# Group phase of the pairwise-MLP layer: the hidden-activation ring, the arena layout of the rings, and the matmul order of the product stage

A Trainium2 kernel in raw Bass, reviewed for correctness before it was run.

## The reference

~~~python
import numpy as np
import jax
import jax.numpy as jnp
def _softmax(x, axis=-1):
    return jax.nn.softmax(x, axis=axis)
def _gelu(x):
    return jax.nn.gelu(x, approximate=True)
def _silu(x):
    return jax.nn.silu(x)
def _sigmoid(x):
    return jax.nn.sigmoid(x)
def _layernorm(x, axis=-1, eps=1e-05):
    m = jnp.mean(x, axis=axis, keepdims=True)
    v = jnp.var(x, axis=axis, keepdims=True)
    return (x - m) / jnp.sqrt(v + eps)
def _scatter_add(tgt, idx, src, axis=0):
    return tgt.at[idx].add(src)
def _segment_sum(src, seg, n):
    return jax.ops.segment_sum(src, seg, n)
kernel_name = 'mk_adj_preln_d4_adj_r2_ebcba3'
def setup_inputs(seed: int=0):
    np.random.seed(seed)
    _w = jnp.asarray
    def _rec_inputs():
        import jax
        import jax.numpy as jnp
        _gk = jax.random.key(seed)
        x = -0.0002928 + 1 * jax.random.normal(jax.random.fold_in(_gk, 1), (64, 128, 128), jnp.float32)
        _w = (1.0 + jnp.arange(128, dtype=jnp.float32)) ** (-0.5)
        _w = _w / _w.mean()
        _pij = jnp.clip(0.125 * _w[:, None] * _w[None, :], 0.0, 1.0)
        _a = jax.random.uniform(jax.random.fold_in(_gk, 2), (64, 128, 128)) < _pij
        _a = jnp.logical_or(_a, jnp.swapaxes(_a, -1, -2))
        _a = jnp.logical_or(_a, jnp.eye(128, dtype=bool))
        _af = _a.astype(jnp.float32)
        _af = _af * jax.random.uniform(jax.random.fold_in(_gk, 3), (64, 128, 128), jnp.float32, 0.05, 1)
        adj = _af
        _nm = jnp.ones((64, 128), dtype=bool)
        nodemask = _nm
        return (x, adj, nodemask)
    x, adj, nodemask = _rec_inputs()
    def _L0_gnn_setup():
        import jax, jax.numpy as jnp
        import numpy as np
        NFEAT, NHID = (128, 128)
        key = jax.random.key(seed)
        k1, k2, k3, k4 = jax.random.split(key, 4)
        x = jax.random.normal(k1, (32, 512, NFEAT), dtype=jnp.float32)
        adj = jax.random.uniform(k2, (32, 512, 512), dtype=jnp.float32)
        bound = 1.0 / np.sqrt(NHID)
        W = jax.random.uniform(k3, (NFEAT, NHID), dtype=jnp.float32, minval=-bound, maxval=bound)
        b = jax.random.uniform(k4, (NHID,), dtype=jnp.float32, minval=-bound, maxval=bound)
        return {'x': x, 'adj': adj, 'W': W, 'b': b}
    _L0_gnn_all = _L0_gnn_setup()
    _L0_gnn_in = {k: v for k, v in _L0_gnn_all.items() if k in ('W', 'b')}
    del _L0_gnn_all
    def _L1_gnn_setup():
        import jax, jax.numpy as jnp
        import numpy as np
        B, S, H, HID = (1, 512, 128, 128)
        LN_EPS = 1e-05
        def _layernorm(y, gamma, beta):
            mu = jnp.mean(y, axis=-1, keepdims=True)
            var = jnp.mean(jnp.square(y - mu), axis=-1, keepdims=True)
            return (y - mu) * jax.lax.rsqrt(var + LN_EPS) * gamma + beta
        key = jax.random.key(seed)
        ks = jax.random.split(key, 8)
        x = jax.random.normal(ks[0], (B, S, H), dtype=jnp.float32)
        adj = jax.random.uniform(ks[1], (B, S, S), dtype=jnp.float32)
        W1 = jax.random.normal(ks[2], (2 * H, HID), dtype=jnp.float32) / np.sqrt(2 * H)
        b1 = jnp.zeros((HID,), dtype=jnp.float32)
        W2 = jax.random.normal(ks[3], (HID, HID), dtype=jnp.float32) / np.sqrt(HID)
        b2 = jnp.zeros((HID,), dtype=jnp.float32)
        gamma = jnp.ones((HID,), dtype=jnp.float32)
        beta = jnp.zeros((HID,), dtype=jnp.float32)
        return {'x': x, 'adj': adj, 'W1': W1, 'b1': b1, 'W2': W2, 'b2': b2, 'gamma': gamma, 'beta': beta}
    _L1_gnn_all = _L1_gnn_setup()
    _L1_gnn_in = {k: v for k, v in _L1_gnn_all.items() if k in ('W1', 'b1', 'W2', 'b2', 'gamma', 'beta')}
    del _L1_gnn_all
    def _L2_gnn_setup():
        import jax, jax.numpy as jnp
        import numpy as np
        BS, N, D_IN, D_OUT = (8, 1024, 128, 128)
        key = jax.random.key(seed)
        k1, k2, k3, k4 = jax.random.split(key, 4)
        x = jax.random.normal(k1, (BS, N, D_IN), dtype=jnp.float32)
        adj = jax.random.uniform(k2, (BS, N, N), dtype=jnp.float32)
        theta = jax.random.normal(k3, (D_IN, D_OUT), dtype=jnp.float32) * (1.0 / np.sqrt(D_OUT))
        bias = jax.random.normal(k4, (D_OUT,), dtype=jnp.float32) * (1.0 / np.sqrt(D_OUT))
        return {'x': x, 'adj': adj, 'theta': theta, 'bias': bias}
    _L2_gnn_all = _L2_gnn_setup()
    _L2_gnn_in = {k: v for k, v in _L2_gnn_all.items() if k in ('theta', 'bias')}
    del _L2_gnn_all
    def _L3_gnn_setup():
        import jax, jax.numpy as jnp
        import numpy as np
        B, N, F, H = (16, 512, 128, 128)
        key = jax.random.key(seed)
        k1, k2, k3, k4, k5 = jax.random.split(key, 5)
        x = jax.random.normal(k1, (B, N, F), dtype=jnp.float32)
        adjacency = (jax.random.uniform(k2, (B, N, N)) < 0.05).astype(jnp.float32)
        node_mask = jax.random.uniform(k3, (B, N)) < 0.9
        W1 = jax.random.normal(k4, (F, H), dtype=jnp.float32) / np.sqrt(F)
        b1 = jnp.zeros((H,), dtype=jnp.float32)
        W2 = jax.random.normal(k5, (H, F), dtype=jnp.float32) / np.sqrt(H)
        b2 = jnp.zeros((F,), dtype=jnp.float32)
        eps = jnp.zeros((1,), dtype=jnp.float32)
        return {'x': x, 'adjacency': adjacency, 'node_mask': node_mask, 'W1': W1, 'b1': b1, 'W2': W2, 'b2': b2, 'eps': eps}
    _L3_gnn_all = _L3_gnn_setup()
    _L3_gnn_in = {k: v for k, v in _L3_gnn_all.items() if k in ('W1', 'b1', 'W2', 'b2', 'eps')}
    del _L3_gnn_all
    return {'x': x, 'adj': adj, 'nodemask': nodemask, 'L0_gnn_W': _L0_gnn_in['W'], 'L0_gnn_b': _L0_gnn_in['b'], 'L1_gnn_W1': _L1_gnn_in['W1'], 'L1_gnn_b1': _L1_gnn_in['b1'], 'L1_gnn_W2': _L1_gnn_in['W2'], 'L1_gnn_b2': _L1_gnn_in['b2'], 'L1_gnn_gamma': _L1_gnn_in['gamma'], 'L1_gnn_beta': _L1_gnn_in['beta'], 'L2_gnn_theta': _L2_gnn_in['theta'], 'L2_gnn_bias': _L2_gnn_in['bias'], 'L3_gnn_W1': _L3_gnn_in['W1'], 'L3_gnn_b1': _L3_gnn_in['b1'], 'L3_gnn_W2': _L3_gnn_in['W2'], 'L3_gnn_b2': _L3_gnn_in['b2'], 'L3_gnn_eps': _L3_gnn_in['eps']}
def reference(x, adj, nodemask, L0_gnn_W, L0_gnn_b, L1_gnn_W1, L1_gnn_b1, L1_gnn_W2, L1_gnn_b2, L1_gnn_gamma, L1_gnn_beta, L2_gnn_theta, L2_gnn_bias, L3_gnn_W1, L3_gnn_b1, L3_gnn_W2, L3_gnn_b2, L3_gnn_eps):
    import jax
    import jax.numpy as jnp
    def _L0_gnn_ref(x, adj, W, b):
        import jax, jax.numpy as jnp
        import numpy as np
        NFEAT, NHID = (128, 128)
        support = jnp.einsum('bnf,fh->bnh', x, W)
        out = jnp.einsum('bnm,bmh->bnh', adj, support) + b
        return jax.nn.relu(out)
    def _L1_gnn_ref(x, adj, W1, b1, W2, b2, gamma, beta):
        import jax, jax.numpy as jnp
        import numpy as np
        B, S, H, HID = (1, 512, 128, 128)
        LN_EPS = 1e-05
        def _layernorm(y, gamma, beta):
            mu = jnp.mean(y, axis=-1, keepdims=True)
            var = jnp.mean(jnp.square(y - mu), axis=-1, keepdims=True)
            return (y - mu) * jax.lax.rsqrt(var + LN_EPS) * gamma + beta
        hi = jnp.einsum('bsh,hk->bsk', x, W1[:H])
        hj = jnp.einsum('bsh,hk->bsk', x, W1[H:])
        h = jax.nn.relu(hi[:, :, None, :] + hj[:, None, :, :] + b1)
        y = jnp.einsum('bijk,kl->bijl', h, W2) + b2
        y = _layernorm(y, gamma, beta)
        out = jnp.einsum('bij,bijh->bih', adj, y)
        return out
    def _L2_gnn_ref(x, adj, theta, bias):
        import jax, jax.numpy as jnp
        import numpy as np
        BS, N, D_IN, D_OUT = (8, 1024, 128, 128)
        n = adj.shape[1]
        adj = adj + jnp.eye(n, dtype=adj.dtype)
        deg = jnp.sum(adj, axis=2)
        d_inv_sqrt = 1.0 / jnp.sqrt(deg)
        adj_norm = adj * d_inv_sqrt[:, :, None] * d_inv_sqrt[:, None, :]
        support = jnp.einsum('bni,io->bno', x, theta)
        out = jnp.einsum('bnm,bmo->bno', adj_norm, support) + bias
        return out
    def _L3_gnn_ref(x, adjacency, node_mask, W1, b1, W2, b2, eps):
        import jax, jax.numpy as jnp
        import numpy as np
        B, N, F, H = (16, 512, 128, 128)
        x_agg = jnp.einsum('bnf,bnm->bmf', x, adjacency)
        h = (1.0 + eps) * x + x_agg
        y = jnp.maximum(h @ W1 + b1, 0.0) @ W2 + b2
        return jnp.where(node_mask[..., None], y, jnp.zeros((), dtype=y.dtype))
    h = jnp.maximum(_layernorm(x, axis=-1), 0.0)
    x = x + _L0_gnn_ref(h, adj, L0_gnn_W, L0_gnn_b)
    h = jnp.maximum(_layernorm(x, axis=-1), 0.0)
    x = x + _L1_gnn_ref(h, adj, L1_gnn_W1, L1_gnn_b1, L1_gnn_W2, L1_gnn_b2, L1_gnn_gamma, L1_gnn_beta)
    h = jnp.maximum(_layernorm(x, axis=-1), 0.0)
    x = x + _L2_gnn_ref(h, adj, L2_gnn_theta, L2_gnn_bias)
    h = jnp.maximum(_layernorm(x, axis=-1), 0.0)
    x = x + _L3_gnn_ref(h, adj, nodemask, L3_gnn_W1, L3_gnn_b1, L3_gnn_W2, L3_gnn_b2, L3_gnn_eps)
    return x
_drawn_inputs = setup_inputs
def setup_inputs(seed=0):
    import zlib
    import numpy as np
    out = dict(_drawn_inputs(seed))
    spreads = {'L1_gnn_b1': (0.0, 0.1),
     'L1_gnn_b2': (0.0, 0.1),
     'L1_gnn_gamma': (1.0, 0.2),
     'L1_gnn_beta': (0.0, 0.1),
     'L3_gnn_b1': (0.0, 2.0),
     'L3_gnn_b2': (0.0, 0.8)}
    factors = {'L0_gnn_b': 4.085, 'L2_gnn_bias': 8.0}
    for name, (base, spread) in spreads.items():
        noise = np.random.default_rng([zlib.crc32(name.encode()), seed]).standard_normal(out[name].shape)
        drawn = base * np.exp(spread * noise) if base else spread * noise
        out[name] = jnp.asarray(drawn.astype(out[name].dtype))
    for name, factor in factors.items():
        out[name] = (out[name] * factor).astype(out[name].dtype)
    return out
~~~

## The kernel before

This version passed the check below.

~~~python
from contextlib import ExitStack
import concourse.bass as bass
from concourse import mybir
F32 = mybir.dt.float32
BF16 = mybir.dt.bfloat16
F16 = mybir.dt.float16
U8 = mybir.dt.uint8
ALU = mybir.AluOpType
ACT = mybir.ActivationFunctionType
AX = mybir.AxisListType
P = 128
GRAPHS = 64
EPS = 1e-5
NB = 4
CW = NB * P
SLOTS = 4
ROUNDS = GRAPHS // (NB * SLOTS)
CHUNKS = GRAPHS // NB
UG = 8
GW = UG * P
GROUPS = GRAPHS * P // UG
RING = 4
ZRING = 3
BODY = RING * ZRING
HEAD = GROUPS % BODY
ITERS = (GROUPS - HEAD) // BODY
assert HEAD == RING
GPG = P // UG
QUAD = 4
QUADS = P // QUAD
PARTS = 3
DVE_UNITS = 1
ACT_UNITS = UG - DVE_UNITS
SZ = 64.0
SW = 64.0
def gnn_stack(nc, x, adj, nodemask, w0, b0, w1, b1, w2, b2, gamma, beta, theta, bias2,
              w31, b31, w32, b32, eps3, out):
    a_scratch = nc.dram_tensor("a_scratch", [GRAPHS, PARTS, P, P], BF16, kind="Internal").ap()
    with ExitStack() as ctx:
        def sb(name, shape, dt=F32):
            return ctx.enter_context(nc.sbuf_tensor(name, shape, dt))
        def sem(name):
            return ctx.enter_context(nc.semaphore(name))
        X = sb("X", [P, GRAPHS * P])
        ADJT = sb("ADJT", [P, GRAPHS * P])
        NAT = sb("NAT", [P, GRAPHS * P])
        BT = sb("BT", [P, GRAPHS * P])
        S = sb("S", [P, GRAPHS])
        DINV = sb("DINV", [P, GRAPHS])
        DSQ = sb("DSQ", [P, GRAPHS])
        MASK = sb("MASK", [P, GRAPHS])
        W0 = sb("W0", [P, P]); W1A = sb("W1A", [P, P]); W1B = sb("W1B", [P, P]); W2 = sb("W2", [P, P])
        W2C = sb("W2C", [P, P])
        NW2C = sb("NW2C", [P, P])
        TH = sb("TH", [P, P]); W31 = sb("W31", [P, P]); W32 = sb("W32", [P, P])
        B0R = sb("B0R", [P, P]); B2R = sb("B2R", [P, P]); BETAR = sb("BETAR", [P, P])
        BIAS2R = sb("BIAS2R", [P, P]); B32R = sb("B32R", [P, P])
        B2C = sb("B2C", [P, P])
        B1 = sb("B1", [P, 1]); NB1 = sb("NB1", [P, 1]); B31 = sb("B31", [P, 1])
        GAM = sb("GAM", [P, 1]); E3 = sb("E3", [P, 1]); E3P1 = sb("E3P1", [P, 1]); EPSC = sb("EPSC", [P, 1])
        MEANS = sb("MEANS", [P, 4])
        IDENT = sb("IDENT", [P, P])
        GAMS = sb("GAMS", [P, 1])
        DIAGE = sb("DIAGE", [P, P])
        NHALF = sb("NHALF", [P, UG])
        MRAW = sb("MRAW", [GRAPHS, P], U8); MROW = sb("MROW", [GRAPHS, P])
        SEL = sb("SEL", [P, QUADS, P], BF16)
        RINGS = 4 * SLOTS * CW
        assert (ZRING + RING) * GW <= RINGS
        ARENA = sb("ARENA", [P, RINGS + SLOTS * CW + SLOTS * CW * PARTS // 2])
        def share(first, words, dt=F32):
            t = ARENA[:, first:first + words]
            return t if dt == F32 else t.bitcast(dt)
        H, TT, T1, AF = ([share((k * SLOTS + c) * CW, CW).rearrange("p (b l) -> p b l", b=NB) for c in range(SLOTS)]
                         for k in range(4))
        ADJ = [share(RINGS + c * CW, CW).rearrange("p (b l) -> p b l", b=NB) for c in range(SLOTS)]
        APART = [share(RINGS + SLOTS * CW + c * CW * PARTS // 2, CW * PARTS // 2, BF16)
                 .rearrange("p (b t l) -> p b t l", b=NB, t=PARTS) for c in range(SLOTS)]
        def slots(name, shape):
            return [sb(f"{name}{c}", shape) for c in range(SLOTS)]
        ST = slots("ST", [P, NB, 6]); MV = slots("MV", [P, NB, 2])
        SD = slots("SD", [P, NB]); RS = slots("RS", [P, NB]); NM = slots("NM", [P, NB])
        RSD = slots("RSD", [P, NB]); NMD = slots("NMD", [P, NB])
        HID = share(0, ZRING * GW).rearrange("p (r u j) -> p r u j", r=ZRING, u=UG)
        ZH = share(ZRING * GW, RING * GW // 2, F16).rearrange("p (r u l) -> p r u l", r=RING, u=UG)
        ZL = share(ZRING * GW + RING * GW // 2, RING * GW // 2, F16).rearrange("p (r u l) -> p r u l", r=RING, u=UG)
        JUNK = share(RINGS + SLOTS * CW, RING * ACT_UNITS * P // 2, BF16).rearrange("p (r u l) -> p r u l", r=RING, u=ACT_UNITS)
        AROWS = sb("AROWS", [P, 2, QUAD * P], BF16)
        STZ = sb("STZ", [P, RING, DVE_UNITS, 6])
        VAR = sb("VAR", [P, RING, UG, 2])
        VE = sb("VE", [P, RING, UG]); RSTD = sb("RSTD", [P, RING, UG]); W32F = sb("W32F", [P, RING, UG])
        W16 = sb("W16", [P, RING, UG, 2], F16)
        PS = ctx.enter_context(nc.psum_tensor("PS", [P, 8, 512], F32))
        def bank(c, k):
            return PS[:, 2 * c + k, :].rearrange("p (b l) -> p b l", b=NB)
        def chunk(t, n):
            return t[:, bass.ds(n * CW, CW)].rearrange("p (b l) -> p b l", b=NB)
        def group_at(it, k):
            return it * BODY + (HEAD + k)
        def slot(k):
            return (HEAD + k) % RING
        def zslot(k):
            return (HEAD + k) % ZRING
        def pair_bank(k):
            return 6 + k // 2 % 2
        def graph_of_group(g):
            if isinstance(g, int):
                return g // GPG
            return nc.s_assert_within(g >> (GPG.bit_length() - 1), 0, GRAPHS - 1,
                                      skip_runtime_bounds_check_because="g is below GROUPS")
        def rows4(t):
            return t[:, :].rearrange("p (o l) -> p o l", o=1).broadcast_to([P, NB, P])
        def cols4(t, n):
            return t[:, bass.ds(n * NB, NB)].rearrange("p (b o) -> p b o", o=1).broadcast_to([P, NB, P])
        weights_in = sem("weights_in"); passed = sem("passed")
        const_step = sem("const_step"); pool_const = sem("pool_const"); ident_ready = sem("ident_ready")
        setup_step = sem("setup_step"); setup_done = sem("setup_done")
        mask_turned = sem("mask_turned")
        loaded = [sem(f"loaded{c}") for c in range(SLOTS)]
        reloaded = [sem(f"reloaded{c}") for c in range(SLOTS)]
        a_stored = [sem(f"a_stored{c}") for c in range(SLOTS)]
        out_stored = [sem(f"out_stored{c}") for c in range(SLOTS)]
        class Norm:
            def __init__(self, n):
                self.stats, self.var, self.std, self.rstd, self.scale, self.scaled, self.h = (
                    sem(f"ln{n}_{s}") for s in ("stats", "var", "std", "rstd", "scale", "scaled", "h"))
        ln = [Norm(n) for n in range(4)]
        adj_turned = sem("adj_turned"); adjt_kept = sem("adjt_kept"); rowsum = sem("rowsum")
        l0_agg = sem("l0_agg"); l0_agg_copied = sem("l0_agg_copied"); l0_out = sem("l0_out")
        l0_biased = sem("l0_biased"); x1_ready = sem("x1_ready")
        h_turned = sem("h_turned"); h_turned_copied = sem("h_turned_copied")
        ab_ready = sem("ab_ready"); na_kept = sem("na_kept"); b_kept = sem("b_kept")
        a_prod = sem("a_prod"); a_full = sem("a_full"); a_part0 = sem("a_part0")
        a_rest = sem("a_rest"); a_part1 = sem("a_part1"); a_part2 = sem("a_part2")
        rows_in = sem("rows_in"); hid_ready = sem("hid_ready"); z_ready = sem("z_ready")
        zl_ready = sem("zl_ready")
        act_used = sem("act_used")
        bn_done = sem("bn_done"); var_ready = sem("var_ready")
        weight_step = sem("weight_step"); weight_high = sem("weight_high"); weight_ready = sem("weight_ready")
        ring_free = sem("ring_free"); u_free = sem("u_free")
        deg_ready = sem("deg_ready"); deg_root = sem("deg_root"); dinv_ready = sem("dinv_ready")
        beta_prod = sem("beta_prod"); beta_added = sem("beta_added"); u_scaled = sem("u_scaled"); u_turned = sem("u_turned")
        x2_ready = sem("x2_ready"); bias_added = sem("bias_added")
        l2_agg = sem("l2_agg"); l2_agg_copied = sem("l2_agg_copied"); l2_out = sem("l2_out")
        l2_normed = sem("l2_normed"); x3_ready = sem("x3_ready")
        l3_agg = sem("l3_agg"); l3_agg_copied = sem("l3_agg_copied"); l3_mid = sem("l3_mid")
        l3_relu = sem("l3_relu"); l3_out = sem("l3_out"); l3_biased = sem("l3_biased")
        l3_masked = sem("l3_masked"); x4_ready = sem("x4_ready")
        WEIGHT_LOADS = 17
        def wait_apart(eng, semaphore, count):
            eng.wait_ge(semaphore, count)
            eng.sem_inc(passed, 1)
        block = ctx.enter_context(nc.Block())
        @block.sync
        def _(sp):
            def column(v):
                return v.rearrange("(p o) -> p o", o=1)
            def everywhere(v):
                return v.rearrange("(o l) -> o l", o=1).broadcast_to([P, P])
            def load(n, c):
                sp.dma_start(chunk(X, n), x[bass.ds(n * NB, NB)].rearrange("b n f -> n b f")).then_inc(loaded[c], 16)
                sp.dma_start(ADJ[c][:], adj[bass.ds(n * NB, NB)].rearrange("b n f -> n b f")).then_inc(loaded[c], 16)
            def store_a(n, c):
                sp.wait_ge(a_part2, n + 1)
                sp.dma_start(a_scratch[bass.ds(n * NB, NB)].rearrange("b t i l -> i (b t) l"),
                             APART[c][:].rearrange("p b t l -> p (b t) l")).then_inc(a_stored[c], 16)
            for c in range(SLOTS):
                load(c, c)
                sp.sem_inc(a_stored[c], 16)
            for dst, src in ((W0, w0), (W1A, w1[0:P]), (W1B, w1[P:2 * P]), (W2, w2), (TH, theta),
                             (W31, w31), (W32, w32), (B0R, everywhere(b0)), (B2R, everywhere(b2)),
                             (BETAR, everywhere(beta)), (BIAS2R, everywhere(bias2)), (B32R, everywhere(b32)),
                             (B1, column(b1)), (B31, column(b31)), (GAM, column(gamma)),
                             (E3, eps3.rearrange("(o l) -> o l", o=1).broadcast_to([P, 1])), (MRAW, nodemask)):
                sp.dma_start(dst[:], src).then_inc(weights_in, 16)
            with sp.Fori(1, ROUNDS) as r:
                for c in range(SLOTS):
                    sp.wait_ge(adj_turned, r * SLOTS + (c + 1 - SLOTS))
                    sp.wait_ge(rowsum, r * SLOTS + (c + 1 - SLOTS))
                    load(r * SLOTS + c, c)
                for c in range(SLOTS):
                    store_a((r - 1) * SLOTS + c, c)
            for c in range(SLOTS):
                store_a((ROUNDS - 1) * SLOTS + c, c)
            for c in range(SLOTS):
                sp.wait_ge(a_stored[c], 16 * (ROUNDS + 1))
            def load_rows(b, slot):
                sp.dma_start(AROWS[0:PARTS * QUADS, slot, :],
                             a_scratch[b].rearrange("t (q s) l -> (t q) (s l)", s=QUAD)).then_inc(rows_in, 16)
            load_rows(0, 0)
            sp.wait_ge(rows_in, 16)
            load_rows(1, 1)
            with sp.Fori(1, GRAPHS // 2) as t:
                for k in range(2):
                    wait_apart(sp, rows_in, t * 32 + 16 * k)
                    wait_apart(sp, z_ready, t * (2 * GPG) + GPG * (k - 1))
                    load_rows(t * 2 + k, k)
            def reload(n, c):
                sp.dma_start(ADJ[c][:], adj[bass.ds(n * NB, NB)].rearrange("b n f -> n b f")).then_inc(reloaded[c], 16)
            def store_out(n, c):
                sp.wait_ge(x4_ready, n + 1)
                sp.dma_start(out[bass.ds(n * NB, NB)].rearrange("b n f -> n b f"), chunk(X, n)).then_inc(out_stored[c], 16)
            for c in range(SLOTS):
                reload(c, c)
            with sp.Fori(1, ROUNDS) as r:
                for c in range(SLOTS):
                    sp.wait_ge(l3_agg, r * SLOTS + (c + 1 - SLOTS))
                    reload(r * SLOTS + c, c)
                for c in range(SLOTS):
                    store_out((r - 1) * SLOTS + c, c)
            for c in range(SLOTS):
                store_out((ROUNDS - 1) * SLOTS + c, c)
            for c in range(SLOTS):
                sp.wait_ge(out_stored[c], 16 * ROUNDS)
        @block.gpsimd
        def _(pool):
            nc.gpsimd.memset(IDENT[:], 0.0).then_inc(const_step, 1)
            nc.gpsimd.memset(SEL[:], 0.0).then_inc(const_step, 1)
            nc.gpsimd.memset(AROWS[:], 0.0).then_inc(pool_const, 1)
            nc.gpsimd.memset(NHALF[:], -0.5).then_inc(pool_const, 1)
            nc.gpsimd.memset(EPSC[:], EPS).then_inc(pool_const, 1)
            pool.wait_ge(const_step, 2)
            nc.gpsimd.affine_select(out=IDENT[:], in_=IDENT[:], compare_op=ALU.not_equal, fill=1.0, base=0,
                                    pattern=[[-1, P]], channel_multiplier=1).then_inc(ident_ready, 1)
            for t in range(PARTS):
                pool.wait_ge(const_step, 2 + t)
                nc.gpsimd.affine_select(out=SEL[:], in_=SEL[:], compare_op=ALU.not_equal, fill=1.0, base=-QUADS * t,
                                        pattern=[[-1, QUADS], [0, P]], channel_multiplier=1).then_inc(const_step, 1)
            with pool.Fori(0, ROUNDS) as r:
                for c in range(SLOTS):
                    n = r * SLOTS + c
                    pool.wait_ge(a_part0, n + 1)
                    nc.gpsimd.tensor_tensor(AF[c][:], AF[c][:], APART[c][:, :, 0, :], ALU.subtract).then_inc(a_rest, 1)
                for c in range(SLOTS):
                    n = r * SLOTS + c
                    pool.wait_ge(a_part1, n + 1)
                    nc.gpsimd.tensor_tensor(APART[c][:, :, 2, :], AF[c][:], APART[c][:, :, 1, :],
                                            ALU.subtract).then_inc(a_part2, 1)
            pool.wait_ge(adjt_kept, CHUNKS)
            pool.wait_ge(pool_const, 3)
            def weights(g, k):
                s = slot(k)
                wait_apart(pool, var_ready, g + 1)
                nc.gpsimd.tensor_scalar(VE[:, s], VAR[:, s, :, 1], 1.0 / (SZ * SZ * SW * SW), EPS / (SW * SW),
                                        ALU.mult, ALU.add).then_inc(weight_step, 1)
                pool.wait_ge(weight_step, g * 2 + 1)
                nc.gpsimd.tensor_tensor(RSTD[:, s], VE[:, s], NHALF[:], ALU.pow).then_inc(weight_step, 1)
                pool.wait_ge(weight_step, g * 2 + 2)
                turned = ADJT[:, bass.ds(g * UG, UG)]
                nc.gpsimd.tensor_tensor(W32F[:, s], RSTD[:, s], turned, ALU.mult)
                nc.gpsimd.tensor_tensor(W16[:, s, :, 0], RSTD[:, s], turned, ALU.mult).then_inc(weight_high, 1)
            for k in range(-HEAD, 0):
                weights(HEAD + k, k)
            with pool.Fori(0, ITERS) as it:
                for k in range(BODY):
                    weights(group_at(it, k), k)
            pool.wait_ge(u_free, GROUPS // 2 + 2)
            with pool.Fori(0, ROUNDS) as r:
                for c in range(SLOTS):
                    n = r * SLOTS + c
                    if c == 0:
                        pool.wait_ge(rowsum, CHUNKS)
                    nc.gpsimd.tensor_tensor(T1[c][:], rows4(BETAR), cols4(S, n), ALU.mult).then_inc(beta_prod, 1)
                for c in range(SLOTS):
                    n = r * SLOTS + c
                    pool.wait_ge(beta_prod, n + 1)
                    nc.gpsimd.tensor_tensor(chunk(X, n), chunk(X, n), T1[c][:], ALU.add).then_inc(beta_added, 1)
                for c in range(SLOTS):
                    n = r * SLOTS + c
                    wait_apart(pool, ln[2].h, n + 1)
                    nc.gpsimd.tensor_tensor(chunk(X, n), chunk(X, n), rows4(BIAS2R), ALU.add).then_inc(bias_added, 1)
                pool.wait_ge(x4_ready, r * SLOTS + SLOTS)
        @block.scalar
        def _(act):
            def norm_std(L, c, n):
                act.wait_ge(L.var, n + 1)
                nc.scalar.activation(SD[c][:], MV[c][:, :, 1], ACT.Sqrt, bias=EPSC[:, 0:1]).then_inc(L.std, 1)
            def norm_relu(L, c, n, rs, nm, ready):
                wait_apart(act, ready, n + 1)
                for b in range(NB):
                    ins = nc.scalar.activation(H[c][:, b, :], X[:, bass.ds(n * CW + b * P, P)], ACT.Relu,
                                               bias=nm[c][:, b:b + 1], scale=rs[c][:, b:b + 1])
                ins.then_inc(L.h, 1)
            act.wait_ge(pool_const, 3)
            act.wait_ge(setup_done, 1)
            with act.Fori(0, ROUNDS) as r:
                for c in range(SLOTS):
                    n = r * SLOTS + c
                    act.wait_ge(adj_turned, n + 1)
                    nc.scalar.activation(chunk(ADJT, n), bank(c, 0), ACT.Copy).then_inc(adjt_kept, 1)
                for c in range(SLOTS):
                    norm_std(ln[0], c, r * SLOTS + c)
                for c in range(SLOTS):
                    norm_relu(ln[0], c, r * SLOTS + c, RS, NM, ln[0].scale)
                for c in range(SLOTS):
                    n = r * SLOTS + c
                    act.wait_ge(l0_agg, n + 1)
                    nc.scalar.activation(TT[c][:], bank(c, 1), ACT.Copy).then_inc(l0_agg_copied, 1)
                for c in range(SLOTS):
                    norm_std(ln[1], c, r * SLOTS + c)
                for c in range(SLOTS):
                    norm_relu(ln[1], c, r * SLOTS + c, RS, NM, ln[1].scale)
                for c in range(SLOTS):
                    n = r * SLOTS + c
                    act.wait_ge(h_turned, n + 1)
                    nc.scalar.activation(TT[c][:], bank(c, 1), ACT.Copy).then_inc(h_turned_copied, 1)
                for c in range(SLOTS):
                    n = r * SLOTS + c
                    act.wait_ge(ab_ready, n + 1)
                    act.wait_ge(a_stored[c], r * 16 + 16)
                    nc.scalar.activation(H[c][:], bank(c, 0), ACT.Identity, bias=NB1[:, 0:1], scale=-1.0)
                    nc.scalar.activation(chunk(NAT, n), bank(c, 0), ACT.Identity, bias=NB1[:, 0:1],
                                         scale=-1.0).then_inc(na_kept, 1)
                for c in range(SLOTS):
                    n = r * SLOTS + c
                    act.wait_ge(a_full, n + 1)
                    nc.scalar.activation(APART[c][:, :, 0, :], AF[c][:], ACT.Copy).then_inc(a_part0, 1)
                for c in range(SLOTS):
                    n = r * SLOTS + c
                    act.wait_ge(a_rest, n + 1)
                    nc.scalar.activation(APART[c][:, :, 1, :], AF[c][:], ACT.Copy).then_inc(a_part1, 1)
            for c in range(SLOTS):
                act.wait_ge(a_stored[c], 16 * (ROUNDS + 1))
            def split(g, k):
                s, z = slot(k), zslot(k)
                act.wait_ge(z_ready, g + 1)
                act.wait_ge(ring_free, g + 1)
                nc.scalar.activation(ZH[:, s].rearrange("p u l -> p (u l)"),
                                     PS[:, 2 * z:2 * z + 2, :].rearrange("p a l -> p (a l)"), ACT.Copy)
                for u in range(ACT_UNITS):
                    col = u % QUAD * P
                    ins = nc.scalar.activation(JUNK[:, s, u, :], PS[:, 2 * z + u // QUAD, col:col + P],
                                               ACT.Square, scale=float(P) ** -0.5, accum_out=VAR[:, s, u, 1:2])
                ins.then_inc(act_used, 1)
            for k in range(-HEAD, 0):
                split(HEAD + k, k)
            with act.Fori(0, ITERS) as it:
                for k in range(BODY):
                    split(group_at(it, k), k)
            act.wait_ge(deg_ready, 1)
            nc.scalar.activation(DSQ[:], DINV[:], ACT.Sqrt).then_inc(deg_root, 1)
            act.wait_ge(u_free, GROUPS // 2 + 2)
            with act.Fori(0, ROUNDS) as r:
                for c in range(SLOTS):
                    n = r * SLOTS + c
                    nc.scalar.activation(AF[c][:], chunk(NAT, n), ACT.Copy, scale=GAMS[:, 0:1]).then_inc(u_scaled, 1)
                for c in range(SLOTS):
                    norm_std(ln[2], c, r * SLOTS + c)
                for c in range(SLOTS):
                    norm_relu(ln[2], c, r * SLOTS + c, RSD, NMD, ln[2].scaled)
                for c in range(SLOTS):
                    n = r * SLOTS + c
                    act.wait_ge(l2_agg, n + 1)
                    nc.scalar.activation(TT[c][:], bank(c, 1), ACT.Copy).then_inc(l2_agg_copied, 1)
                for c in range(SLOTS):
                    norm_std(ln[3], c, r * SLOTS + c)
                for c in range(SLOTS):
                    norm_relu(ln[3], c, r * SLOTS + c, RS, NM, ln[3].scale)
                for c in range(SLOTS):
                    n = r * SLOTS + c
                    act.wait_ge(l3_agg, n + 1)
                    nc.scalar.activation(TT[c][:], bank(c, 1), ACT.Copy).then_inc(l3_agg_copied, 1)
                for c in range(SLOTS):
                    n = r * SLOTS + c
                    act.wait_ge(l3_mid, n + 1)
                    nc.scalar.activation(AF[c][:], bank(c, 0), ACT.Relu, bias=B31[:, 0:1]).then_inc(l3_relu, 1)
                act.wait_ge(l3_out, r * SLOTS + SLOTS)
        @block.vector
        def _(dve):
            def norm_stats(L, c, n):
                for b in range(NB):
                    ins = nc.vector.bn_stats(ST[c][:, b, :], X[:, bass.ds(n * CW + b * P, P)])
                ins.then_inc(L.stats, 1)
            def norm_var(L, c, n):
                wait_apart(dve, L.stats, n + 1)
                for b in range(NB):
                    ins = nc.vector.bn_aggr(MV[c][:, b, :], ST[c][:, b, :])
                ins.then_inc(L.var, 1)
            def norm_rstd(L, c, n):
                dve.wait_ge(L.std, n + 1)
                nc.vector.reciprocal(RS[c][:], SD[c][:]).then_inc(L.rstd, 1)
            def norm_shift(L, c, n):
                dve.wait_ge(L.rstd, n + 1)
                nc.vector.scalar_tensor_tensor(out=NM[c][:], in0=MV[c][:, :, 0], scalar=-1.0, in1=RS[c][:],
                                               op0=ALU.mult, op1=ALU.mult).then_inc(L.scale, 1)
            dve.wait_ge(weights_in, 16 * WEIGHT_LOADS)
            nc.vector.tensor_reduce(MEANS[:, 0:1], W2[:], AX.X, ALU.add)
            nc.vector.tensor_reduce(MEANS[:, 1:2], B2R[:], AX.X, ALU.add)
            nc.vector.tensor_scalar(NB1[:], B1[:], -1.0, None, ALU.mult)
            nc.vector.tensor_copy(MROW[:], MRAW[:])
            nc.vector.tensor_scalar(E3P1[:], E3[:], 1.0, None, ALU.add).then_inc(setup_step, 1)
            dve.wait_ge(setup_step, 1)
            nc.vector.tensor_scalar(MEANS[:, 2:4], MEANS[:, 0:2], 1.0 / P, None, ALU.mult).then_inc(setup_step, 1)
            dve.wait_ge(setup_step, 2)
            dve.wait_ge(ident_ready, 1)
            nc.vector.tensor_scalar(W2C[:], W2[:], MEANS[:, 2:3], SZ, ALU.subtract, ALU.mult)
            nc.vector.tensor_scalar(NW2C[:], W2[:], MEANS[:, 2:3], -SZ, ALU.subtract, ALU.mult)
            nc.vector.tensor_scalar(B2C[:], B2R[:], MEANS[:, 3:4], SZ, ALU.subtract, ALU.mult)
            nc.vector.tensor_scalar(GAMS[:], GAM[:], 1.0 / (SZ * SW), None, ALU.mult)
            nc.vector.tensor_scalar(DIAGE[:], IDENT[:], E3P1[:, 0:1], None, ALU.mult).then_inc(setup_done, 1)
            with dve.Fori(0, ROUNDS) as r:
                for c in range(SLOTS):
                    dve.wait_ge(loaded[c], r * 32 + 32)
                    norm_stats(ln[0], c, r * SLOTS + c)
                for c in range(SLOTS):
                    norm_var(ln[0], c, r * SLOTS + c)
                for c in range(SLOTS):
                    n = r * SLOTS + c
                    nc.vector.tensor_reduce(S[:, bass.ds(n * NB, NB)], ADJ[c][:], AX.X, ALU.add).then_inc(rowsum, 1)
                for c in range(SLOTS):
                    norm_rstd(ln[0], c, r * SLOTS + c)
                for c in range(SLOTS):
                    norm_shift(ln[0], c, r * SLOTS + c)
                for c in range(SLOTS):
                    n = r * SLOTS + c
                    dve.wait_ge(l0_out, n + 1)
                    nc.vector.tensor_tensor(T1[c][:], bank(c, 0), rows4(B0R), ALU.add).then_inc(l0_biased, 1)
                for c in range(SLOTS):
                    n = r * SLOTS + c
                    dve.wait_ge(l0_biased, n + 1)
                    nc.vector.scalar_tensor_tensor(out=chunk(X, n), in0=T1[c][:], scalar=0.0, in1=chunk(X, n),
                                                   op0=ALU.max, op1=ALU.add).then_inc(x1_ready, 1)
                for c in range(SLOTS):
                    wait_apart(dve, x1_ready, r * SLOTS + (c + 1))
                    norm_stats(ln[1], c, r * SLOTS + c)
                for c in range(SLOTS):
                    norm_var(ln[1], c, r * SLOTS + c)
                for c in range(SLOTS):
                    norm_rstd(ln[1], c, r * SLOTS + c)
                for c in range(SLOTS):
                    norm_shift(ln[1], c, r * SLOTS + c)
                for c in range(SLOTS):
                    n = r * SLOTS + c
                    dve.wait_ge(ab_ready, n + 1)
                    nc.vector.tensor_copy(chunk(BT, n), bank(c, 1)).then_inc(b_kept, 1)
                for c in range(SLOTS):
                    n = r * SLOTS + c
                    dve.wait_ge(a_prod, n + 1)
                    nc.vector.tensor_tensor(AF[c][:], bank(c, 0), rows4(B2C), ALU.add).then_inc(a_full, 1)
            def hidden(g, k):
                a = NAT[:, bass.ds(g * UG, UG)]
                b = BT[:, bass.ds(graph_of_group(g) * P, P)]
                nc.vector.tensor_tensor(HID[:, zslot(k)],
                                        a.rearrange("p (u o) -> p u o", o=1).broadcast_to([P, UG, P]),
                                        b.rearrange("p (o j) -> p o j", o=1).broadcast_to([P, UG, P]),
                                        ALU.max).then_inc(hid_ready, 1)
            def keep_u(g, k):
                wait_apart(dve, ring_free, g + (2 + RING))
                nc.vector.tensor_reduce(NAT[:, bass.ds(g * UG, 2 * UG)],
                                        PS[:, pair_bank(k), 0:4 * UG].rearrange("p (i t) -> p i t", t=2),
                                        AX.X, ALU.add).then_inc(u_free, 1)
            def low_weights(g, k):
                s = slot(k)
                dve.wait_ge(weight_high, g + 1)
                nc.vector.tensor_tensor(W16[:, s, :, 1], W32F[:, s], W16[:, s, :, 0],
                                        ALU.subtract).then_inc(weight_ready, 1)
            def group(g, k, ahead):
                s, z = slot(k), zslot(k)
                dve.wait_ge(act_used, g + 1)
                for u in range(DVE_UNITS):
                    col = (ACT_UNITS + u) % QUAD * P
                    ins = nc.vector.bn_stats(STZ[:, s, u, :], PS[:, 2 * z + 1, col:col + P])
                ins.then_inc(bn_done, 1)
                nc.vector.tensor_tensor(ZL[:, s].rearrange("p u l -> p (u l)"),
                                        PS[:, 2 * z:2 * z + 2, :].rearrange("p a l -> p (a l)"),
                                        ZH[:, s].rearrange("p u l -> p (u l)"), ALU.subtract).then_inc(zl_ready, 1)
                wait_apart(dve, bn_done, g + 1)
                for u in range(DVE_UNITS):
                    ins = nc.vector.bn_aggr(VAR[:, s, ACT_UNITS + u, :], STZ[:, s, u, :])
                ins.then_inc(var_ready, 1)
                if ahead:
                    hidden(g + ZRING, k + ZRING)
                if HEAD + k >= 1:
                    low_weights(g - 1, k - 1)
                if k % 2 == 0 and HEAD + k >= 4:
                    keep_u(g - 4, k - 4)
            dve.sem_inc(u_free, 2)
            dve.wait_ge(na_kept, CHUNKS)
            dve.wait_ge(b_kept, CHUNKS)
            dve.wait_ge(a_prod, CHUNKS)
            dve.wait_ge(a_part2, CHUNKS)
            for g in range(ZRING):
                hidden(g, g - HEAD)
            for k in range(-HEAD, 0):
                group(HEAD + k, k, True)
            with dve.Fori(0, ITERS - 1) as it:
                for k in range(BODY):
                    group(group_at(it, k), k, True)
            for k in range(BODY):
                group(group_at(ITERS - 1, k), k, k + ZRING < BODY)
            low_weights(GROUPS - 1, BODY - 1)
            keep_u(GROUPS - 4, BODY - 4)
            keep_u(GROUPS - 2, BODY - 2)
            dve.wait_ge(rowsum, CHUNKS)
            nc.vector.tensor_scalar(DINV[:], S[:], 1.0, None, ALU.add).then_inc(deg_ready, 1)
            dve.wait_ge(deg_root, 1)
            nc.vector.reciprocal(DINV[:], DSQ[:]).then_inc(dinv_ready, 1)
            dve.wait_ge(mask_turned, 1)
            nc.vector.tensor_copy(MASK[:], PS[:, 7, 0:GRAPHS]).then_inc(setup_step, 1)
            with dve.Fori(0, ROUNDS) as r:
                for c in range(SLOTS):
                    n = r * SLOTS + c
                    dve.wait_ge(u_turned, n + 1)
                    dve.wait_ge(beta_added, n + 1)
                    nc.vector.tensor_tensor(chunk(X, n), chunk(X, n), bank(c, 0), ALU.add).then_inc(x2_ready, 1)
                for c in range(SLOTS):
                    wait_apart(dve, x2_ready, r * SLOTS + (c + 1))
                    norm_stats(ln[2], c, r * SLOTS + c)
                for c in range(SLOTS):
                    norm_var(ln[2], c, r * SLOTS + c)
                for c in range(SLOTS):
                    norm_rstd(ln[2], c, r * SLOTS + c)
                for c in range(SLOTS):
                    norm_shift(ln[2], c, r * SLOTS + c)
                for c in range(SLOTS):
                    n = r * SLOTS + c
                    dve.wait_ge(ln[2].scale, n + 1)
                    dve.wait_ge(dinv_ready, 1)
                    nc.vector.tensor_tensor(RSD[c][:], RS[c][:], DINV[:, bass.ds(n * NB, NB)], ALU.mult)
                    nc.vector.tensor_tensor(NMD[c][:], NM[c][:], DINV[:, bass.ds(n * NB, NB)],
                                            ALU.mult).then_inc(ln[2].scaled, 1)
                for c in range(SLOTS):
                    n = r * SLOTS + c
                    dve.wait_ge(l2_out, n + 1)
                    nc.vector.tensor_tensor(T1[c][:], bank(c, 0), cols4(DINV, n), ALU.mult).then_inc(l2_normed, 1)
                for c in range(SLOTS):
                    n = r * SLOTS + c
                    dve.wait_ge(l2_normed, n + 1)
                    dve.wait_ge(bias_added, n + 1)
                    nc.vector.tensor_tensor(chunk(X, n), T1[c][:], chunk(X, n), ALU.add).then_inc(x3_ready, 1)
                for c in range(SLOTS):
                    wait_apart(dve, x3_ready, r * SLOTS + (c + 1))
                    norm_stats(ln[3], c, r * SLOTS + c)
                for c in range(SLOTS):
                    norm_var(ln[3], c, r * SLOTS + c)
                for c in range(SLOTS):
                    norm_rstd(ln[3], c, r * SLOTS + c)
                for c in range(SLOTS):
                    norm_shift(ln[3], c, r * SLOTS + c)
                for c in range(SLOTS):
                    n = r * SLOTS + c
                    dve.wait_ge(l3_out, n + 1)
                    nc.vector.tensor_tensor(T1[c][:], bank(c, 1), rows4(B32R), ALU.add).then_inc(l3_biased, 1)
                for c in range(SLOTS):
                    n = r * SLOTS + c
                    dve.wait_ge(l3_biased, n + 1)
                    dve.wait_ge(setup_step, 3)
                    nc.vector.tensor_tensor(T1[c][:], T1[c][:], cols4(MASK, n), ALU.mult).then_inc(l3_masked, 1)
                for c in range(SLOTS):
                    n = r * SLOTS + c
                    dve.wait_ge(l3_masked, n + 1)
                    nc.vector.tensor_tensor(chunk(X, n), T1[c][:], chunk(X, n), ALU.add).then_inc(x4_ready, 1)
        @block.tensor
        def _(pe):
            def four(dst, c, lhs, rhs, *more):
                pairs = [(lhs, rhs), *more]
                for b in range(NB):
                    for k, (l, m) in enumerate(pairs):
                        ins = nc.tensor.matmul(dst[:, b, :], l(b), m(b), start=(k == 0), stop=(k == len(pairs) - 1))
                return ins
            def graph_of(t, n):
                return lambda b: t[:, bass.ds(n * CW + b * P, P)]
            pe.wait_ge(ident_ready, 1)
            pe.wait_ge(setup_done, 1)
            with pe.Fori(0, ROUNDS) as r:
                for c in range(SLOTS):
                    n = r * SLOTS + c
                    pe.wait_ge(loaded[c], r * 32 + 32)
                    for b in range(NB):
                        ins = nc.tensor.transpose(bank(c, 0)[:, b, :], ADJ[c][:, b, :], IDENT[:])
                    ins.then_inc(adj_turned, 1)
                for c in range(SLOTS):
                    n = r * SLOTS + c
                    pe.wait_ge(adjt_kept, n + 1)
                    pe.wait_ge(ln[0].h, n + 1)
                    four(bank(c, 1), c, lambda b: H[c][:, b, :], graph_of(ADJT, n)).then_inc(l0_agg, 1)
                for c in range(SLOTS):
                    n = r * SLOTS + c
                    pe.wait_ge(l0_agg_copied, n + 1)
                    four(bank(c, 0), c, lambda b: TT[c][:, b, :], lambda b: W0[:]).then_inc(l0_out, 1)
                for c in range(SLOTS):
                    n = r * SLOTS + c
                    pe.wait_ge(ln[1].h, n + 1)
                    for b in range(NB):
                        ins = nc.tensor.transpose(bank(c, 1)[:, b, :], H[c][:, b, :], IDENT[:])
                    ins.then_inc(h_turned, 1)
                for c in range(SLOTS):
                    n = r * SLOTS + c
                    pe.wait_ge(h_turned_copied, n + 1)
                    ht = TT[c][:].rearrange("p b l -> p (b l)")
                    nc.tensor.matmul(PS[:, 2 * c, :], W1A[:], ht, start=True, stop=True)
                    nc.tensor.matmul(PS[:, 2 * c + 1, :], W1B[:], ht, start=True, stop=True).then_inc(ab_ready, 1)
                for c in range(SLOTS):
                    n = r * SLOTS + c
                    pe.wait_ge(na_kept, n + 1)
                    for b in range(NB):
                        ins = nc.tensor.matmul(bank(c, 0)[:, b, :], H[c][:, b, :], NW2C[:], start=True, stop=True)
                    ins.then_inc(a_prod, 1)
                pe.wait_ge(b_kept, r * SLOTS + SLOTS)
                pe.wait_ge(a_full, r * SLOTS + SLOTS)
            def product(g, k):
                z = zslot(k)
                graph = graph_of_group(g)
                pe.wait_ge(rows_in, graph * 16 + 16)
                pe.wait_ge(hid_ready, g + 1)
                if not (isinstance(g, int) and g < ZRING):
                    pe.wait_ge(zl_ready, g + (1 - ZRING))
                for q in range(2):
                    zq = PS[:, 2 * z + q, :]
                    nc.tensor.matmul(zq, SEL[:, bass.ds((g & (GPG - 1)) * 2 + q, 1), :].rearrange("p o j -> p (o j)"),
                                     AROWS[:, bass.ds(graph & 1, 1), :].rearrange("p o l -> p (o l)"),
                                     start=True, stop=False, skip_group_check=True)
                    for u in range(QUAD):
                        ins = nc.tensor.matmul(zq[:, u * P:(u + 1) * P], HID[:, z, QUAD * q + u, :], W2C[:],
                                               start=False, stop=(u == QUAD - 1), skip_group_check=True)
                ins.then_inc(z_ready, 1)
            def weighted_sum(g, k):
                s = slot(k)
                pe.wait_ge(weight_ready, g + 1)
                pe.wait_ge(zl_ready, g + 1)
                if k % 2 == 0:
                    pe.wait_ge(u_free, (g >> 1) + 1)
                for u in range(UG):
                    col = 2 * (k % 2 * UG + u)
                    nc.tensor.matmul(PS[:, pair_bank(k), col:col + 2], ZH[:, s, u, :], W16[:, s, u, :],
                                     start=True, stop=False, skip_group_check=True)
                    ins = nc.tensor.matmul(PS[:, pair_bank(k), col:col + 1], ZL[:, s, u, :], W16[:, s, u, 0:1],
                                           start=False, stop=True, skip_group_check=True)
                ins.then_inc(ring_free, 1)
            pe.wait_ge(pool_const, 3)
            pe.wait_ge(const_step, 2 + PARTS)
            pe.sem_inc(ring_free, RING)
            for k in range(-HEAD, 0):
                product(HEAD + k, k)
            for k in range(-HEAD, 0):
                product(HEAD + k + RING, k + RING)
                weighted_sum(HEAD + k, k)
            with pe.Fori(0, ITERS - 1) as it:
                for k in range(BODY):
                    product(group_at(it, k + RING), k + RING)
                    weighted_sum(group_at(it, k), k)
            for k in range(BODY):
                if k + RING < BODY:
                    product(group_at(ITERS - 1, k + RING), k + RING)
                weighted_sum(group_at(ITERS - 1, k), k)
            pe.wait_ge(zl_ready, GROUPS)
            pe.wait_ge(u_free, GROUPS // 2 + 2)
            nc.tensor.transpose(PS[:, 7, 0:GRAPHS], MROW[:], IDENT[0:GRAPHS, 0:GRAPHS]).then_inc(mask_turned, 1)
            pe.wait_ge(setup_step, 3)
            with pe.Fori(0, ROUNDS) as r:
                for c in range(SLOTS):
                    n = r * SLOTS + c
                    pe.wait_ge(u_scaled, n + 1)
                    for b in range(NB):
                        ins = nc.tensor.transpose(bank(c, 0)[:, b, :], AF[c][:, b, :], IDENT[:])
                    ins.then_inc(u_turned, 1)
                for c in range(SLOTS):
                    n = r * SLOTS + c
                    pe.wait_ge(ln[2].h, n + 1)
                    four(bank(c, 1), c, lambda b: H[c][:, b, :], graph_of(ADJT, n),
                         (lambda b: H[c][:, b, :], lambda b: IDENT[:])).then_inc(l2_agg, 1)
                for c in range(SLOTS):
                    n = r * SLOTS + c
                    pe.wait_ge(l2_agg_copied, n + 1)
                    four(bank(c, 0), c, lambda b: TT[c][:, b, :], lambda b: TH[:]).then_inc(l2_out, 1)
                for c in range(SLOTS):
                    n = r * SLOTS + c
                    pe.wait_ge(ln[3].h, n + 1)
                    pe.wait_ge(reloaded[c], r * 16 + 16)
                    four(bank(c, 1), c, lambda b: H[c][:, b, :], lambda b: ADJ[c][:, b, :],
                         (lambda b: H[c][:, b, :], lambda b: DIAGE[:])).then_inc(l3_agg, 1)
                for c in range(SLOTS):
                    n = r * SLOTS + c
                    pe.wait_ge(l3_agg_copied, n + 1)
                    nc.tensor.matmul(PS[:, 2 * c, :], W31[:], TT[c][:].rearrange("p b l -> p (b l)"),
                                     start=True, stop=True).then_inc(l3_mid, 1)
                for c in range(SLOTS):
                    n = r * SLOTS + c
                    pe.wait_ge(l3_relu, n + 1)
                    four(bank(c, 1), c, lambda b: AF[c][:, b, :], lambda b: W32[:]).then_inc(l3_out, 1)
                pe.wait_ge(l3_biased, r * SLOTS + SLOTS)
_ARGS = ["x", "adj", "nodemask", "L0_gnn_W", "L0_gnn_b", "L1_gnn_W1", "L1_gnn_b1", "L1_gnn_W2", "L1_gnn_b2",
         "L1_gnn_gamma", "L1_gnn_beta", "L2_gnn_theta", "L2_gnn_bias", "L3_gnn_W1", "L3_gnn_b1", "L3_gnn_W2",
         "L3_gnn_b2", "L3_gnn_eps"]
def kernel(**inputs):
    import numpy as _np
    import concourse.bacc as _bacc
    from concourse import mybir as _mybir
    from concourse.bass_utils import run_bass_kernel_spmd as _run
    nc = _bacc.Bacc("TRN2", target_bir_lowering=False, num_devices=1)
    arrays, args = {}, []
    for name in _ARGS:
        a = _np.ascontiguousarray(inputs[name])
        if a.dtype == _np.bool_:
            a = a.view(_np.uint8)
        arrays[f"in_{name}"] = a
        args.append(nc.dram_tensor(f"in_{name}", a.shape, _mybir.dt.from_np(a.dtype), kind="ExternalInput").ap())
    out = nc.dram_tensor("out_x", (GRAPHS, P, P), F32, kind="ExternalOutput").ap()
    gnn_stack(nc, *args, out)
    r = _run(nc, [arrays], core_ids=[0])
    return r.results[0]["out_x"]
~~~

## The change

The hidden tiles move from a three-deep ring tied to the PSUM z-banks to a four-deep ring indexed like the other SBUF rings, so VectorE can prepare them one group further ahead. In the product stage both selector matmuls, which need only the stored A rows and a free z-bank, now run before the wait for the hidden tile. TensorE can then start a group's accumulation while VectorE is still building that tile. The arena views are re-cut to hold the larger ring, and the arithmetic is unchanged.

~~~diff
--- before.py
+++ after.py
@@ -65,9 +65,9 @@
         NHALF = sb("NHALF", [P, UG])
         MRAW = sb("MRAW", [GRAPHS, P], U8); MROW = sb("MROW", [GRAPHS, P])
         SEL = sb("SEL", [P, QUADS, P], BF16)
         RINGS = 4 * SLOTS * CW
-        assert (ZRING + RING) * GW <= RINGS
+        assert 2 * RING * GW <= RINGS
         ARENA = sb("ARENA", [P, RINGS + SLOTS * CW + SLOTS * CW * PARTS // 2])
         def share(first, words, dt=F32):
             t = ARENA[:, first:first + words]
             return t if dt == F32 else t.bitcast(dt)
@@ -80,11 +80,11 @@
             return [sb(f"{name}{c}", shape) for c in range(SLOTS)]
         ST = slots("ST", [P, NB, 6]); MV = slots("MV", [P, NB, 2])
         SD = slots("SD", [P, NB]); RS = slots("RS", [P, NB]); NM = slots("NM", [P, NB])
         RSD = slots("RSD", [P, NB]); NMD = slots("NMD", [P, NB])
-        HID = share(0, ZRING * GW).rearrange("p (r u j) -> p r u j", r=ZRING, u=UG)
-        ZH = share(ZRING * GW, RING * GW // 2, F16).rearrange("p (r u l) -> p r u l", r=RING, u=UG)
-        ZL = share(ZRING * GW + RING * GW // 2, RING * GW // 2, F16).rearrange("p (r u l) -> p r u l", r=RING, u=UG)
+        HID = share(0, RING * GW).rearrange("p (r u j) -> p r u j", r=RING, u=UG)
+        ZH = share(RING * GW, RING * GW // 2, F16).rearrange("p (r u l) -> p r u l", r=RING, u=UG)
+        ZL = share(RING * GW * 3 // 2, RING * GW // 2, F16).rearrange("p (r u l) -> p r u l", r=RING, u=UG)
         JUNK = share(RINGS + SLOTS * CW, RING * ACT_UNITS * P // 2, BF16).rearrange("p (r u l) -> p r u l", r=RING, u=ACT_UNITS)
         AROWS = sb("AROWS", [P, 2, QUAD * P], BF16)
         STZ = sb("STZ", [P, RING, DVE_UNITS, 6])
         VAR = sb("VAR", [P, RING, UG, 2])
@@ -439,9 +439,9 @@
                     nc.vector.tensor_tensor(AF[c][:], bank(c, 0), rows4(B2C), ALU.add).then_inc(a_full, 1)
             def hidden(g, k):
                 a = NAT[:, bass.ds(g * UG, UG)]
                 b = BT[:, bass.ds(graph_of_group(g) * P, P)]
-                nc.vector.tensor_tensor(HID[:, zslot(k)],
+                nc.vector.tensor_tensor(HID[:, slot(k)],
                                         a.rearrange("p (u o) -> p u o", o=1).broadcast_to([P, UG, P]),
                                         b.rearrange("p (o j) -> p o j", o=1).broadcast_to([P, UG, P]),
                                         ALU.max).then_inc(hid_ready, 1)
             def keep_u(g, k):
@@ -468,9 +468,9 @@
                 for u in range(DVE_UNITS):
                     ins = nc.vector.bn_aggr(VAR[:, s, ACT_UNITS + u, :], STZ[:, s, u, :])
                 ins.then_inc(var_ready, 1)
                 if ahead:
-                    hidden(g + ZRING, k + ZRING)
+                    hidden(g + RING, k + RING)
                 if HEAD + k >= 1:
                     low_weights(g - 1, k - 1)
                 if k % 2 == 0 and HEAD + k >= 4:
                     keep_u(g - 4, k - 4)
@@ -478,17 +478,17 @@
             dve.wait_ge(na_kept, CHUNKS)
             dve.wait_ge(b_kept, CHUNKS)
             dve.wait_ge(a_prod, CHUNKS)
             dve.wait_ge(a_part2, CHUNKS)
-            for g in range(ZRING):
+            for g in range(RING):
                 hidden(g, g - HEAD)
             for k in range(-HEAD, 0):
                 group(HEAD + k, k, True)
             with dve.Fori(0, ITERS - 1) as it:
                 for k in range(BODY):
                     group(group_at(it, k), k, True)
             for k in range(BODY):
-                group(group_at(ITERS - 1, k), k, k + ZRING < BODY)
+                group(group_at(ITERS - 1, k), k, k + RING < BODY)
             low_weights(GROUPS - 1, BODY - 1)
             keep_u(GROUPS - 4, BODY - 4)
             keep_u(GROUPS - 2, BODY - 2)
             dve.wait_ge(rowsum, CHUNKS)
@@ -598,22 +598,23 @@
                     ins.then_inc(a_prod, 1)
                 pe.wait_ge(b_kept, r * SLOTS + SLOTS)
                 pe.wait_ge(a_full, r * SLOTS + SLOTS)
             def product(g, k):
-                z = zslot(k)
+                s, z = slot(k), zslot(k)
                 graph = graph_of_group(g)
                 pe.wait_ge(rows_in, graph * 16 + 16)
-                pe.wait_ge(hid_ready, g + 1)
                 if not (isinstance(g, int) and g < ZRING):
                     pe.wait_ge(zl_ready, g + (1 - ZRING))
                 for q in range(2):
-                    zq = PS[:, 2 * z + q, :]
-                    nc.tensor.matmul(zq, SEL[:, bass.ds((g & (GPG - 1)) * 2 + q, 1), :].rearrange("p o j -> p (o j)"),
+                    nc.tensor.matmul(PS[:, 2 * z + q, :],
+                                     SEL[:, bass.ds((g & (GPG - 1)) * 2 + q, 1), :].rearrange("p o j -> p (o j)"),
                                      AROWS[:, bass.ds(graph & 1, 1), :].rearrange("p o l -> p (o l)"),
                                      start=True, stop=False, skip_group_check=True)
-                    for u in range(QUAD):
-                        ins = nc.tensor.matmul(zq[:, u * P:(u + 1) * P], HID[:, z, QUAD * q + u, :], W2C[:],
-                                               start=False, stop=(u == QUAD - 1), skip_group_check=True)
+                pe.wait_ge(hid_ready, g + 1)
+                for u in range(UG):
+                    col = u % QUAD * P
+                    ins = nc.tensor.matmul(PS[:, 2 * z + u // QUAD, col:col + P], HID[:, s, u, :], W2C[:],
+                                           start=False, stop=(u % QUAD == QUAD - 1), skip_group_check=True)
                 ins.then_inc(z_ready, 1)
             def weighted_sum(g, k):
                 s = slot(k)
                 pe.wait_ge(weight_ready, g + 1)
~~~

## The check

The check is the build for the chip, then a run in the instruction-level simulator with its race detector on. The run must end, and the outputs must be finite and agree with the reference within bounds. The ways it can end:

A. it passes
B. a data race: two accesses to the same memory (SBUF, PSUM or DRAM) that nothing orders, a PSUM bank conflict among them
C. a semaphore race: a wait that different increments can meet, or an increment or clear that is not ordered with a wait and can change what the wait sees
D. deadlock or hang: instructions wait on each other for ever, whether the build finds the cycle, the simulator stops, or the run times out
E. NaN or inf turns up in an output or on the way
F. wrong values: finite, but they differ from the reference by more than the check allows
G. a read of memory that was never written or still holds another tile's data, or an access out of bounds
H. the build refuses the kernel: no space, an operand or instruction that the hardware rules do not allow, or a check of the builder such as low-precision accumulation
I. the chip stops the program with an error

## The review, before the run

**Arena layout.** `RINGS` is 8192 words and `2 * RING * GW` is 8192, so the assert holds with no slack. HID takes words 0–4095 (the old H and TT), ZH 4096–6143 (T1) and ZL 6144–8191 (AF). ADJ and JUNK start at or beyond 8192 and are untouched.

**Entering the phase.**
- HID now covers all of TT. VectorE waits for `na_kept`, `b_kept`, `a_prod` and `a_part2` at 16. TT's last reader is the W1A/W1B matmul pair, ordered through `ab_ready` and then `na_kept`. H's last reader is `a_prod`.
- ZL now covers all of AF. The last AF access is GpSimd's `a_part2` instruction, which follows ScalarE's `a_part1` read.
- ZH now covers all of T1. ScalarE's first write waits on `z_ready`. That follows `hid_ready`, which follows VectorE's T1 reads, themselves confirmed by `x1_ready`.

**Leaving the phase.** GpSimd (T1) and ScalarE (AF, H, TT) wait for `u_free` at 514, which is 2 + 512. The last `keep_u` waits on the last `ring_free`, so every product and weighted sum is finished.

**HID ring.** Since 12 % 4 = 0 and `HEAD` is 4, `slot(k)` equals g % 4 in every trip. The z-bank stays g % 3. `hidden(g + RING)` rewrites slot g % 4 after `dve.wait_ge(act_used, g + 1)`. ScalarE raised that after `z_ready` ≥ g+1, so product g has finished reading the slot. The producer and `HID[:, s, u, :]` use the same index.

**Counts.** Hidden tiles: 4 initial + 4 head + 84·12 in the loop + 8 in the tail (`k + RING < BODY`) = 1024. The largest g in the loop is 83·12 + 15 + 4 = 1015 and in the tail 1023. NAT, BT and `graph_of_group` stay in range. PE waits for up to 1024 on `hid_ready`.

**Place of least trust: the selector matmuls ahead of `pe.wait_ge(hid_ready, g + 1)`.** They overwrite z-banks without the ordering that wait used to give.
- Groups 0–2 have no `zl_ready` wait and write banks 0–5. PE left the first phase through `b_kept` and `a_full` at 16, which cover VectorE's last reads. ScalarE's reads were covered earlier by `na_kept` and `h_turned_copied`. No PSUM reader remains.
- From g = 3, PE waits for `zl_ready` ≥ g−2, so group g−3 is drained. VectorE waited for `act_used` before that subtraction, so ScalarE's reads are finished.
- The `bn_stats` read of group g−3 used to be covered as well through `bn_done` and `hid_ready`. It now rests on preceding the ZL subtraction in VectorE's in-order stream. The passing kernel already relies on a later completion covering earlier instructions. The ZH copy has no increment, for instance, yet is read after `act_used`; H is likewise read after `na_kept`.

**PSUM accumulation.** Two groups are now open together, in different banks. As the Trainium skill's PSUM page says, a starting matmul clears written-bits only in its own 2 KiB bank. Each selector matmul covers all 512 columns, and the eight `start=False` matmuls add to banks 2z and 2z+1 at `u % QUAD * P`. The addition order per element is unchanged, so the numerics are too.

**AROWS.** `rows_in` still guards the read. The reload waits for `z_ready` on the graph's last group, whose increment follows the selector matmuls in PE order.

**Deadlock.** Product g+4 needs hidden g+4, now issued in VectorE group g instead of g+1, and ZL of group g+1. Group g+1 needs product g+1 and weighted sum g−3, both earlier on PE. `keep_u(g-4)` needs weighted sum g−3, also earlier. No cycle appears, and the moved dependency is looser than before.

**NAT in place.** `keep_u` writes the columns of groups g−4 and g−3, while `hidden` reads those of g+4. They are disjoint.

**Build.** A register-valued wait in front of a static fp32 matmul already occurs in the `l2_agg_copied` stage. Tile shapes and dtypes are legal as before.

Chances: A 0.91, B 0.04, C 0.01, D 0.01, E 0.005, F 0.01, G 0.005, H 0.005, I 0.005.

Forecast: A

## The result

The version passed the check.

## Which parts matter

Each of these was run through the same check:

- the change without its part at lines 69 to 69 (from `assert (ZRING + RING) * GW <= RINGS`) of the kernel before: passed the check
- the change without its part at lines 84 to 86 (from `HID = share(0, ZRING * GW).rearrange("p (r u j) -> p r u j", r=ZRING, `) of the kernel before: was refused by the build ("IndexError: index 3 for dimension 1 is out of range [0, 3) for [128, 3, 8, 128]. Note bass does not support negative indexing. /   line 700, in kernel: gnn_stack(nc, *args, out) /   line 368, in gnn_stack: @block.vector")
- the change without its part at lines 602 to 615 (from `z = zslot(k)`) of the kernel before: failed with a data race ("RaceCondition: Single-core race (core 0) / READ(ARENA) without proper synchronization with prior op WRITE(ARENA) which is DVE instruction #419, but this READ is only synchronized with DVE instructions through #417. / Prior Instruction I-1866 : DVE TensorTensor out=[dt.float32@ARENA_set:[[13312, 128], [1, 1024]]] in=[dt.float32@NAT_set+32:[[8192, 128], [1, 8], [0, 128]], dt.float32@BT_set:[[8192, 128], [0, 8], [1, 128]]] op=AluOpType.max  update:S[hid_ready]++1")

## Why

**One index for writer and reader of the hidden ring.** VectorE writes `HID[:, slot(k)]` and TensorE reads `HID[:, s, u, :]` with `s, z = slot(k), zslot(k)`. `BODY` is 12 and `HEAD` is 4, so in every trip the SBUF slot is g % 4 and the z-bank is g % 3.

The run that kept the old product stage shows what happens when they differ. That stage reads slot g % 3 while VectorE fills slot g % 4. The reported write takes `NAT_set+32`. A group uses `UG` = 8 columns, so this is hidden tile 4, written to slot 0 at the start of `ARENA`. Product 3 has z = 0 and would read that slot with no newer wait on VectorE than `hid_ready` at 4 and `zl_ready` at 1. Neither covers hidden tile 4. The message does not name the reading instruction; product 3 is the one that fits.

**Reuse of a slot.** `hidden(g + RING, k + RING)` rewrites the slot of group g. It comes after `dve.wait_ge(act_used, g + 1)`, and ScalarE raises that only after `act.wait_ge(z_ready, g + 1)`. `z_ready` is raised by the product's last matmul, so product g has finished with the slot.

**Depth, prologue and tail agree.** The prologue `for g in range(RING)`, the distance `g + RING` and the tail test `k + RING < BODY` give 4 + 4 + 84·12 + 8 = 1024 hidden tiles, one per group. A tail test left at `ZRING` would ask at k = 8 for group 1024, past the 8192 columns of `NAT` (not run). A prologue left at `ZRING` would skip hidden tile 3 and leave the total at 1023, while the last product waits for 1024 (not run).

**The views.** HID takes words 0–4095, ZH 4096–6143 and ZL 6144–8191 of the 8192 in `RINGS`. With the old views the build refused index 3 on a dimension of size 3, because the fourth prologue tile needs slot 3. The new assert only guards: the version that kept the old assert passed, since 7168 ≤ 8192 is also true.

**Selector matmuls ahead of `pe.wait_ge(hid_ready, g + 1)`.**
- For groups 0–2 nothing waits on `zl_ready`. The banks are free because TensorE closed its first phase with `pe.wait_ge(b_kept, r * SLOTS + SLOTS)` and the same wait on `a_full`, both 16 in the last round. Earlier waits on `na_kept` and `h_turned_copied` cover ScalarE's reads.
- From group 3 on, `pe.wait_ge(zl_ready, g + (1 - ZRING))` means group g−3's subtraction is done. VectorE waited for `act_used` first, so ScalarE had finished with the bank. The `bn_stats` read precedes the subtraction on VectorE.

Moving the selectors above the `zl_ready` wait as well could overwrite banks still being read (not run).

**Accumulation.** The two selectors open groups in banks 2z and 2z+1. The Trainium skill's page "PSUM — Partial Sum Buffer" says a starting matmul clears written-bits only in its own 2 KiB bank. The second selector therefore does not disturb the first, and each element is still summed in the old order.

**Not settled.** The left-out product part held both the new index and the new matmul order, so no run tests the order alone. The changes to the write index, the distance, the prologue and the tail were not left out separately. No timing is shown.

## On a chip

A simulator pass leaves open whether VectorE's `bn_stats` read, whose own `bn_done` no longer stands before the selector matmuls, is finished on a chip when `zl_ready`, raised by the later subtraction, lets TensorE overwrite the bank; an overlap there would be a PSUM collision, which the Trainium skill's page "PSUM — Partial Sum Buffer" says ends in an error and wrong data. That page also says the VectorE queue is strict FIFO, which speaks for the order, but no chip run is shown. Whether the deeper ring gains any time is not shown either.

## The review in hindsight

The forecast was right. The deciding step was the one under "Place of least trust". It asked what the wait on `hid_ready` had also been ordering, and replaced that order line by line: `b_kept` and `a_full` for groups 0–2, then `zl_ready` at g−2 together with `act_used` for the rest. It also noticed that `bn_stats` had lost its cover through `bn_done` and now rests on VectorE's program order. The passing run agrees, and the race message that speaks of being synchronized "through #417" fits a detector that counts an engine's instructions as a prefix.

The HID ring step mattered as much. "The producer and `HID[:, s, u, :]` use the same index" is the property whose absence produced the race in the run with the old product stage. The review checked it together with the reuse wait `act_used` and the total of 1024. Its arena sums are right; the refusal seen with the old views was over the slot index, not the word ranges. No real flaw is visible.

## What to carry to other kernels

When a ring gets a new depth, check that its views, the writer's index, the reader's index, the prologue, the look-ahead distance and the tail test all change together; here old views were refused by the build and the old product stage, with its old reader index, was a data race. When an instruction moves ahead of a wait, list everything that wait ordered, not only the operand it was named for, and find a remaining line for each item. A capacity assert is only a guard: this kernel passed with the old one, and the old views got past the new one before the build refused them, so it does not show that the views agree.
